# A change to a kernel

A Trainium2 kernel in raw Bass. Each change is traced through the code before it is run; then its result is given, and at the end why.

## The inputs

The reference program's inputs, by name, type and shape:

~~~text
x: float32 [2, 1024, 256]
ctx_768: float32 [2, 154, 192]
L0_attn_Wq: float32 [256, 256]
L0_attn_bq: float32 [256]
L0_attn_Wk: float32 [256, 256]
L0_attn_bk: float32 [256]
L0_attn_Wv: float32 [256, 256]
L0_attn_bv: float32 [256]
L0_attn_Wf: float32 [256, 256]
L0_attn_bf: float32 [256]
L0_xattn_Wq: float32 [256, 256]
L0_xattn_bq: float32 [256]
L0_xattn_Wk: float32 [192, 256]
L0_xattn_bk: float32 [256]
L0_xattn_Wv: float32 [192, 256]
L0_xattn_bv: float32 [256]
L0_xattn_Wo: float32 [256, 256]
L0_xattn_bo: float32 [256]
L0_ffn_router_w: float32 [256, 8]
L0_ffn_w1: float32 [8, 256, 704]
L0_ffn_v1: float32 [8, 256, 704]
L0_ffn_w2: float32 [8, 704, 256]
L0_ffn_bias: float32 [256]
L1_attn_W_qkv: float32 [256, 768]
L1_attn_b_qkv: float32 [768]
L1_attn_W_out: float32 [256, 256]
L1_attn_b_out: float32 [256]
L1_xattn_wq: float32 [256, 256]
L1_xattn_bq: float32 [256]
L1_xattn_wk: float32 [192, 256]
L1_xattn_bk: float32 [256]
L1_xattn_wv: float32 [192, 256]
L1_xattn_bv: float32 [256]
L1_xattn_wo: float32 [256, 256]
L1_xattn_bo: float32 [256]
L1_ffn_g1: float32 [256]
L1_ffn_Wq: float32 [256, 256]
L1_ffn_Wdkv: float32 [256, 128]
L1_ffn_Wuk: float32 [128, 256]
L1_ffn_Wuv: float32 [128, 256]
L1_ffn_Wo: float32 [256, 256]
L1_ffn_g2: float32 [256]
L1_ffn_gate_w: float32 [256, 8]
L1_ffn_w1: float32 [8, 256, 512]
L1_ffn_w2: float32 [8, 512, 256]
~~~

## The kernel

This version passes the check below. Parts that the changes do not touch are left out, as marked.

~~~python
from contextlib import ExitStack
import numpy as np
import concourse.bass as bass
from concourse import mybir
F32 = mybir.dt.float32
BF16 = mybir.dt.bfloat16
I32 = mybir.dt.int32
U32 = mybir.dt.uint32
ACT = mybir.ActivationFunctionType
ALU = mybir.AluOpType
AX = mybir.AxisListType
ds = bass.ds
P = 128
NB, S, D = 2, 1024, 256
T = NB * S
NT = T // P
TPB = S // P
DC = D // P
H, HD = 16, 16
HG = 4
# ... lines 21 to 23 left out
NX = 8
F0, F1 = 704, 512
# ... lines 26 to 33 left out
NPLACE = 4
def wait(eng, sem, value, start=0):
# ... lines 36 to 47 left out
        elif mode in ("fwd", "causal"):
# ... lines 49 to 61 left out
    for key, (eng, us, lag, needs) in tasks.items():
# ... lines 63 to 65 left out
        same = kinds.setdefault(key[0], [])
# ... lines 67 to 70 left out
        if key not in tail:
            tail[key] = tasks[key][1] + max([lag + tail_of(x) for x, lag in users[key]], default=tasks[key][2])
        return tail[key]
    for key in tasks:
        tail_of(key)
    for key in (("ahead", 0), ("esplit", 0), ("eload", 0)):
        if key in tail:
            tail[key] += 1000.0
    return tail
def order_by(tasks, rank):
    kinds = {}
    for kind, n in tasks:
        kinds.setdefault(kind, []).append(n)
    needs = {key: [x for x in tasks[key][3] if x in tasks] for key in tasks}
    place, free, end, order = {kind: 0 for kind in kinds}, {}, {}, {}
    for _ in range(len(tasks)):
        ready = []
        for kind, numbers in kinds.items():
            if place[kind] < len(numbers):
                key = (kind, numbers[place[kind]])
                if all(x in end for x in needs[key]):
                    eng = tasks[key][0]
                    ready.append((max([free.get(eng, 0.0)] + [end[x] for x in needs[key]]), eng, key))
        first = min(ready)
        start, eng, key = max([x for x in ready if x[1] == first[1] and x[0] <= first[0] + 0.1],
                              key=lambda x: rank[x[2]])
        free[eng] = start + tasks[key][1]
        end[key] = free[eng] + tasks[key][2]
        order.setdefault(eng, []).append(key)
        place[key[0]] += 1
    return order, max([us for eng, us in free.items() if eng != "SP"] + [end.get(("eload", 0), 0.0) - 2.0])
def list_order(tasks):
    draw = np.random.RandomState(1)
    tail = path_lengths(tasks)
    kinds = sorted({kind for kind, n in tasks})
    rank, best = tail, order_by(tasks, tail)
    for turn in range(150):
        shift = dict(zip(kinds, draw.uniform(-8.0, 8.0, len(kinds))))
        other = {key: (rank if turn % 2 else tail)[key] + shift[key[0]] + draw.uniform(-0.5, 0.5) for key in tasks}
        found = order_by(tasks, other)
# ... lines 111 to 118 stand in the diff
        self.q_scr, self.k_scr = q_scr, k_scr
        self.mrow = STK + (6 if alibi else 0)
        self.loads = 9 + (2 if alibi else 0)
        self.groups = [(s, i) for i in (0, 2, 1, 3) for s in range(2)]
        self.jobs = [(g, qh) for g in range(len(self.groups)) for qh in range(2)]
        self.modes = [modes[s] for s, i in self.groups]
        self.pair = 1 if modes[0] == "full" else 2
        self.ahead = 4 if modes[0] == "full" else 5
        self.steps, self.job_start, self.spans = [], [], []
        for g, qh in self.jobs:
            self.job_start.append(len(self.steps))
            for qh_, kb, key0, c0, c1, diag, first, end in attention_steps(self.modes[g], S):
                if qh_ == qh:
                    self.steps.append((len(self.job_start) - 1, kb, c0, c1, diag, first, end))
        self.job_start.append(len(self.steps))
        self.spans = [per_bank_heads(c1 - c0) for _, _, c0, c1, _, _, _ in self.steps]
        self.spans_before = [0]
        for x in self.spans:
            self.spans_before.append(self.spans_before[-1] + len(x))
# ... lines 138 to 144 stand in the diff
    def max_units(mode, qh):
        units = []
        for qb in range(4 * qh, 4 * qh + 4):
            lo = qb * P if mode == "bwd" else 0
            hi = (qb + 1) * P if mode in ("fwd", "causal") else S
            width = hi - lo
            per = 4 if width <= 256 else 2 if width <= 512 else 1
            units += [(tuple(range(h, h + per)), qb, lo, width) for h in range(0, HG, per)]
# ... lines 153 to 157 left out
    def plan(self):
        score = [sum(0.03 + max(0.05, w / 2400) + (0.06 if diag is not None else 0) for _ in range(HG))
                 for w, diag in ((c1 - c0, diag) for _, _, c0, c1, diag, _, _ in self.steps)]
        took = [0.5 + 2.35 * (c1 - c0) / 512 for _, _, c0, c1, _, _, _ in self.steps]
        at = np.concatenate([[0], np.cumsum(took)])
        cost = [[0.1 + len(u[0]) * u[3] * 1.06e-3 for u in units] for units in self.units]
        spent = np.cumsum([sum(c) for c in cost])
        pace, now, done, j = {}, 0.0, spent[0], 1
# ... lines 166 to 172 stand in the diff
            for i in range(j, j + best + 1):
                for n, x in enumerate(cost[i]):
                    c += x
                    pace["A", i, n] = now + (c - done) / slopes[best]
            now, done, j = max(now, due[best]), spent[j + best], j + best + 1
        free = {"PE": 0.0, "ACT": 0.0, "DVE": 0.0}
        exps, pvs, copied = [], [], []
        loaded = {0: 0.0, 1: 8.0, 2: 16.0}
        self.early = [("A", 0, n) for n in range(self.n_early)] + ([("MT", 0)] if self.moved_early else [])
        self.events, self.turn = [], {e: n for n, e in enumerate(self.early)}
        st = [(k, n) for k in range(len(self.steps)) for n in range(len(self.spans[k]))]
        mx = [("A", j, n) for j in range(len(self.jobs)) for n in range(len(self.units[j]))]
        n_st = n_pv = 0
        n_mx, moved = self.n_early, int(self.moved_early)
        taken, landed = [0.0] * len(self.early), {0: 1.0} if moved else {}
# ... lines 188 to 190 left out
        def on_dve(ready, cost):
            free["DVE"] = max(free["DVE"], ready) + cost
            return free["DVE"]
        while n_st < len(st) or n_mx < len(mx) or n_pv < len(self.steps) or moves or outs:
            now, ready = free["PE"], []
            if n_st < len(st):
# ... lines 197 to 203 stand in the diff
                if g in loaded and j < moved + 2 and (j != 1 or moved):
                    ready.append((max(loaded[g], region_free()), pace[mx[n_mx]], "A"))
            if moves:
                when = max(region_free(), taken[self.turn["A", moves[0], len(self.units[moves[0]]) - 1]])
                ready.append((when, -2.0, "MT"))
            if outs:
                ready.append((max(region_free(), copied[outs[0]]), -2.0, "OT"))
            if n_pv < len(self.steps):
                done = self.spans_before[n_pv + self.pair]
# ... lines 213 to 219 stand in the diff
                when = now
            else:
                when, _, what = min(ready)
            if what == "ST":
                k, n = st[n_st]
                j, _, c0, c1, diag, first, end = self.steps[k]
# ... lines 226 to 228 left out
                exps.append(free["ACT"])
                self.events.append(("ST", k, n))
                n_st += 1
                if n_st == len(st) or st[n_st][0] != k:
                    g = self.jobs[j][0]
                    if end and self.jobs[j][1] == 1 and g + 3 < len(self.groups):
                        loaded[g + 3] = free["PE"] + 12.0
            elif what == "A":
                e = mx[n_mx]
                heads, qb, key0, width = self.units[e[1]][e[2]]
                masks = len(heads) * 0.06 if self.modes[self.jobs[e[1]][0]] != "full" and not self.adds(e[1], e[2]) \
# ... lines 240 to 242 left out
                self.events.append(e)
# ... lines 244 to 247 left out
            elif what == "MT":
# ... lines 249 to 251 left out
                self.events.append(("MT", j))
                taken.append(on_dve(free["PE"] + 0.2, 0.3))
                landed[j] = taken[-1] + 4.5
                moved = j + 1
            elif what == "PV":
                free["PE"] = when + 0.15
                for k in range(n_pv, n_pv + self.pair):
# ... lines 259 to 261 left out
                    self.events.append(("PV", k))
                n_pv += self.pair
                if end:
                    self.events.append(("OC", j))
                    copied.append(on_dve(free["PE"] + 0.2, 0.7))
                    outs.append(j)
            else:
                j = outs.pop(0)
                free["PE"] = when + 0.45
                self.turn["OT", j] = len(self.turn)
                self.events.append(("OT", j))
# ... lines 273 to 279 stand in the diff
        self.groups = [(s, i) for i in (0, 2, 1, 3) for s in range(2)]
        self.jobs = [(g, qh) for g in range(len(self.groups)) for qh in range(2)]
        self.tiles = HG + 1
# ... lines 283 to 295 stand in the diff
        free = {"PE": 0.0, "ACT": 0.0, "DVE": 0.0}
        loaded = {g: 6.0 * g for g in range(len(self.groups))}
        exps, clips, waiting, pvs, copied = [], [], [], [], []
        self.early = [("A", 0, n) for n in range(4)] + [("MT", 0)]
        self.events, self.turn = [], {e: n for n, e in enumerate(self.early)}
        n_st = n_pv = 0
        n_mx, moved = 4, 1
        taken, landed = [0.0] * len(self.early), {0: 1.0}
# ... lines 304 to 306 left out
        def on_dve(ready, cost):
            free["DVE"] = max(free["DVE"], ready) + cost
            return free["DVE"]
        def clip_until(time):
            while waiting and exps[waiting[0]] <= max(free["DVE"], time):
                no = waiting.pop(0)
                j, (kind, n) = no // np_, self.parts[no % np_]
                self.events.append(("CL", j, n))
                clips.append(on_dve(exps[no], 0.62))
        while n_st < nj * np_ or n_mx < 4 * nj or n_pv < 2 * nj or moves or outs:
            now, ready = free["PE"], []
# ... lines 318 to 327 stand in the diff
                when = max(region_free(), taken[self.turn["A", moves[0], 3]])
                ready.append((when, -2.0, "MT"))
            if outs:
                ready.append((max(region_free(), copied[outs[0]]), -2.0, "OT"))
            if n_pv < 2 * nj:
                j, packed = divmod(n_pv, 2)
                if self.clip:
                    clip_until(now)
                    need, have = j * self.tiles + HG + packed, clips
# ... lines 337 to 343 stand in the diff
            open_now = [(k, r, w) for r, k, w in ready if r <= now + 0.05]
            if open_now:
                _, _, what = min(open_now)
                when = now
            else:
                when, _, what = min(ready)
            if what == "ST":
                j, n = divmod(n_st, np_)
# ... lines 352 to 354 left out
                exps.append(free["ACT"])
                self.events.append(("ST", j, n))
                if self.clip and kind == "S":
                    waiting.append(n_st)
                n_st += 1
            elif what == "A":
# ... lines 361 to 364 left out
                self.events.append(("A", j, n))
# ... lines 366 to 395 left out
        self.est = max(free.values())
# ... lines 397 to 399 left out
def build_decoder(nc, a, out):
    stack = ExitStack()
    with stack:
        words = 52900
        arena = stack.enter_context(nc.sbuf_tensor("arena", [P, words], F32))
        psum = stack.enter_context(nc.psum_tensor("psum", [P, 8 * 512], F32))
        bank = [psum[:, 512 * n:512 * n + 512] for n in range(8)]
        sems = {}
        def sem(name):
            if name not in sems:
                sems[name] = stack.enter_context(nc.semaphore(name))
            return sems[name]
# ... lines 412 to 441 left out
        xts = xts_flat.rearrange("p (c t) -> p c t", c=DC)
# ... lines 443 to 452 left out
        w2_high = take(2 * NX * D)
# ... lines 454 to 487 left out
        xts_all = arena[:, att_base + 2 * stack_words:att_base + 2 * stack_words + DC * T].rearrange("p (c t) -> p c t", c=DC)
# ... lines 489 to 539 left out
        def setup_pool(pool):
# ... lines 541 to 563 left out
            pool.wait_ge(c0, 2)
            nc.gpsimd.memset(pick_max[STK:STK + 3, :], 1.0).then_inc(c0, 1)
# ... lines 566 to 573 stand in the diff
            row = 0
            for n, _ in PARTS:
# ... lines 576 to 603 left out
        def token_stage(name, wn, source, norm, rms, outs, w, x_out=True, h_rows=None, final=False,
                        early_sp=None, following=None, between_sp=None, next_weights=True, context=None):
            def t(n):
                return sem(f"tok_{n}")
# ... lines 608 to 610 left out
            has_in = source != "x"
            n_pairs, n_halves = NT // 2, NT // 4
            units = []
            for both in ((0, 1), (2, 3)):
                these = []
                for half in both:
                    for o in outs:
                        if o[0] in ("latent", "logits"):
                            these.append((o[0], o, None, half, half))
                        elif o[0] in ("qk", "klat"):
                            these += [(o[0], o, f, half, half) for f in range(2)]
                        elif o[0] in ("v", "vlat"):
                            these += [(o[0], o, None, p, half) for p in (2 * half, 2 * half + 1)]
                if following and both[0] == 0:
                    first = [x for x in these if x[0] == "latent" or x[0] in ("qk", "klat") and x[2] == 0]
                    these = first + [x for x in these if x not in first]
# ... lines 627 to 634 left out
            half_ends = [1 + max([u for u, x in enumerate(units) if x[4] == half], default=-1) for half in range(n_halves)]
            half_begins = [min([u for u, x in enumerate(units) if x[4] == half], default=-1) for half in range(n_halves)]
            n_work = 2 if has_in else 4
            def make_plan():
                tasks = {}
# ... lines 640 to 649 stand in the diff
                        task("PE", "tra", p, 0.55, 0.2, ("rows", p), ("att", p - 2))
                        task("ACT", "att", p, 0.6, 0.15, ("tra", p), ("prj", p - 4))
                        task("PE", "prj", p, 1.75, 0.2, ("att", p), ("add", p - 2))
                    else:
                        task("SP", "load", p, 1.0, 5.0 if p < 4 else 3.5, ("add", p - 4))
                    task("DVE", "add", p, 0.75 if source == "proj" else 1.9, 0.15, ("prj", p), ("load", p),
# ... lines 656 to 664 left out
                    if rms is not None:
# ... lines 666 to 671 left out
                    if units:
                        task("PE", "trx", p, 0.55, 0.2, (normed, p), ("xts", p - 2))
                        task("ACT", "xts", p, 0.65, 0.15, ("trx", p), ("unit", half_end(p // 2 - 2) - 1))
                    if between_sp:
                        task("ACT", "keep", p, 0.6, 2.0, (normed, p))
# ... lines 677 to 683 stand in the diff
                    if kind == "latent":
                        task("ACT", "latent", u, 0.65, 0.15, ("unit", u), ("unit", half_end(half - 2) - 1))
                        task("DVE", "evict", u, 0.1, 0.1, ("latent", u))
                    elif u in qk_no:
                        before = [v for v, n in qk_no.items() if n == qk_no[u] - NPLACE]
                        task("ACT", "first", u, 0.7, 0.15, ("unit", u), *[("store", v) for v in before])
                        task("DVE", "evict", u, 0.8, 0.15, ("first", u), *[("third", v) for v in before])
                        task("ACT", "second", u, 0.63, 0.15, ("evict", u))
                        task("POOL", "third", u, 1.17, 0.2, ("second", u))
                        task("SP", "store", u, 0.9, 3.0, ("third", u))
                    else:
                        task("DVE", "evict", u, 0.25 if kind == "logits" else 0.8, 0.15, ("unit", u))
                if following:
                    crossed = following.keys < S
                    task("SP", "ahead", 0, 1.6 if crossed else 5.5, 3.5, *[("store", v) for v in needed[0]])
                    if crossed:
                        task("SP", "ahead2", 0, 1.6, 3.0, ("ahead", 0), ("tra", n_pairs - 1),
# ... lines 701 to 706 left out
                    if following.moved_early:
                        task("PE", "emove", 0, 0.3, 0.2, ("etake", n))
                        task("DVE", "eneg", 0, 0.3, 0.15, ("emove", 0))
                        task("POOL", "esplit", 0, 2.6 if crossed and following.clip else 2.0, 0.2, ("eneg", 0))
                        task("SP", "eload", 0, 1.6, 2.0, ("esplit", 0))
# ... lines 712 to 720 left out
            def tr_row(u):
                return x_tok[:, u, :] if rms is None else h_row(u)
            def stored(n):
                return 32 * (n // NPLACE)
# ... lines 725 to 734 stand in the diff
                sp.wait_ge(t("third"), n + 1)
                for j in range(2):
                    dst = o[-1][f, j, half // 2]
                    rows = dst[half % 2] if len(dst.shape) == 3 else dst[:, half % 2 * 512:half % 2 * 512 + 512]
# ... lines 739 to 747 left out
            def store_rows(act, p):
                rows = x_tok if rms is None else h_rows
                act.wait_ge(t("xs" if rms is None else "h"), 2 * p + 2)
# ... lines 751 to 756 left out
            def sp_prog(sp):
                if wn is not None and source == "proj" and next_weights:
                    load_weights(sp, wn + 1)
# ... lines 760 to 768 stand in the diff
                    elif kind == "final":
                        store_out(sp, n)
# ... lines 771 to 779 left out
                    elif kind == "eload":
                        following.maxima.load(sp, 0)
                    elif kind == "cload":
                        context.load(sp)
# ... lines 784 to 855 left out
            def act_att(act, p):
                act.wait_ge(t("tra_ps"), p + 1)
                wait(act, t("prj_ps"), p - 3)
                nc.scalar.activation(att[:, ring(p), :, :].rearrange("p t c q -> p (t c q)"),
                                     bank[p % 2][:, :], ACT.Copy).then_inc(t("att"), 1)
# ... lines 861 to 870 left out
            def act_xts(act, p):
# ... lines 872 to 875 left out
                nc.scalar.activation(xts[:, :, at0:at0 + 256].rearrange("p c (t q) -> p c t q", t=2),
                                     bank[4 + p % 2][:, :].rearrange("p (t c q) -> p t c q", t=2, c=DC)
                                     .rearrange("p t c q -> p c t q"), ACT.Copy).then_inc(t("xts"), 1)
            def act_first(act, u):
                kind, o, f, half, _ = units[u]
# ... lines 881 to 884 left out
                if kind == "qk" and o[2] is not None:
                    nc.scalar.activation(places[:, s, 0, :], work_bank(u)[:, :], ACT.Identity,
                                         bias=o[2][:, f:f + 1]).then_inc(t("first"), 1)
                else:
                    nc.scalar.activation(places[:, s, 0, :], work_bank(u)[:, :], ACT.Copy).then_inc(t("first"), 1)
# ... lines 890 to 894 left out
            def act_latent(act, u):
                half = units[u][3]
                act.wait_ge(t("work_ps"), u + 1)
                if half >= 2:
                    act.wait_ge(t("work_ps"), half_end(half - 2))
                nc.scalar.activation(lat[:, half % 2, :], work_bank(u)[:, :], ACT.Copy).then_inc(t("lat"), 1)
# ... lines 901 to 928 left out
            def pe_tra(pe, p):
                pe.wait_ge(t("ats"), p + 1)
                wait(pe, t("att"), p - 1)
                for u in (2 * p, 2 * p + 1):
                    for c in range(DC):
                        at0 = (u % 2) * D + c * P
                        last = nc.tensor.transpose(bank[p % 2][:, at0:at0 + P], ats[:, u % TPB, c * P:c * P + P], ident)
                last.then_inc(t("tra_ps"), 1)
            def pe_prj(pe, p):
                pe.wait_ge(t("att"), p + 1)
                wait(pe, t("r"), p - 1)
                for u in (2 * p, 2 * p + 1):
                    for c in range(DC):
                        last = nc.tensor.matmul(bank[2 + p % 2][:, (u % 2) * D:(u % 2) * D + D], att[:, u % TPB, c, :],
                                                wo[:, c, :], start=(c == 0), stop=(c == DC - 1))
                last.then_inc(t("prj_ps"), 1)
            def pe_trx(pe, p):
                pe.wait_ge(t("xs" if rms is None else "h"), 2 * p + 2)
                wait(pe, t("xts"), p - 1)
                for u in (2 * p, 2 * p + 1):
                    for c in range(DC):
                        at0 = (u % 2) * D + c * P
                        last = nc.tensor.transpose(bank[4 + p % 2][:, at0:at0 + P], tr_row(u)[:, c * P:c * P + P], ident)
                last.then_inc(t("trx_ps"), 1)
            def work_bank(u):
                return bank[8 - n_work + u % n_work]
            def pe_unit(pe, u):
                kind, o, f, part, half = units[u]
                mat, ps = o[1], work_bank(u)
                if u == half_begins[half]:
# ... lines 959 to 965 stand in the diff
                if kind in ("qk", "latent"):
                    for c in range(DC):
                        m = mat[:, c, :] if kind == "latent" else mat[:, c, f * P:f * P + P]
                        last = nc.tensor.matmul(ps[:, :], m, xt[:, c, :], start=(c == 0), stop=(c == DC - 1))
                elif kind == "klat":
                    pe.wait_ge(t("lat"), half + 1)
                    last = nc.tensor.matmul(ps[:, :], mat[:, 0, f * P:f * P + P], lat[:, half % 2, :],
                                            start=True, stop=True)
                elif kind == "vlat":
                    for n in range(2):
                        at0 = (part % 2) * 256 + n * P
                        last = nc.tensor.matmul(ps[:, n * D:n * D + D], lat[:, half % 2, at0:at0 + P], mat[:, 0, :],
                                                start=True, stop=True)
                elif kind == "v":
                    for n in range(2):
                        at0 = (part % 2) * 256 + n * P
                        for c in range(DC):
                            last = nc.tensor.matmul(ps[:, n * D:n * D + D], xt[:, c, at0:at0 + P], mat[:, c, :],
# ... lines 984 to 1040 left out
            def dve_moments(dve, p, n, src, ready, value, done):
                dve.wait_ge(ready, value)
# ... lines 1043 to 1068 left out
            def dve_unit(dve, u):
                kind, o, f, half, _ = units[u]
# ... lines 1071 to 1075 left out
                elif kind in ("qk", "klat"):
# ... lines 1077 to 1079 left out
                    dve.wait_ge(t("first"), n + 1)
# ... lines 1081 to 1150 left out
        class ContextPart:
# ... lines 1152 to 1159 left out
            def t(self, n):
                return sem(f"ctx_{n}")
# ... lines 1162 to 1174 left out
            def load(self, sp):
# ... lines 1176 to 1228 left out
            def act_first(self, act, n):
# ... lines 1230 to 1232 left out
                nc.scalar.activation(parts[:, s, 0, 0:self.n_tok], u_f[:, s, 0:self.n_tok], ACT.Copy)\
                    .then_inc(t("first"), 1)
# ... lines 1235 to 1262 left out
            def dve_rest(self, dve, n):
                t, s = self.t, n % 2
                dve.wait_ge(t("first"), n + 1)
# ... lines 1266 to 1307 left out
        class SelfMaxima:
# ... lines 1309 to 1315 left out
            def t(self, n):
                return sem(f"att_{n}")
            def region(self, turn):
                return psum[:, 1024 * (turn % 2):1024 * (turn % 2) + 1024]
            def load(self, sp, j):
# ... lines 1321 to 1327 left out
            def pe(self, pe, j, n):
# ... lines 1329 to 1342 left out
                for n_h, h in enumerate(heads):
                    base = n_h * pitch
                    for lo in range(0, width, 512):
                        hi = min(width, lo + 512)
# ... lines 1347 to 1407 left out
        class CrossMaxima:
            def __init__(self, at):
                self.at = at
            def t(self, n):
                return sem(f"att_{n}")
            def region(self, turn):
                return psum[:, 1024 * (turn % 2):1024 * (turn % 2) + 1024]
            def load(self, sp, j):
# ... lines 1416 to 1480 left out
        def self_attention_stage(at, bias=None, early_sp=None, extra_sp=None, rows_free=None):
            def t(n):
                return sem(f"att_{n}")
# ... lines 1484 to 1495 left out
            def sp_prog(sp):
# ... lines 1497 to 1503 left out
                for g in range(ng):
                    maxima.load(sp, 2 * g + 1)
                    if g + 2 < ng:
                        if g:
                            sp.wait_ge(t("st_ps"), exps_before(at.job_start[2 * g]))
# ... lines 1509 to 1540 left out
            def pe_scores(pe, k, n):
                j, kb, c0, c1, diag, first, end = at.steps[k]
# ... lines 1543 to 1563 left out
            def pe_values(pe, k):
                j, kb, c0, c1, diag, first, end = at.steps[k]
# ... lines 1566 to 1607 left out
            def dve_copy_out(dve, j):
                dve.wait_ge(t("pv"), last_step[j] + 1)
                nc.vector.tensor_copy(o_sb, bank[o_bank][:, :]).then_inc(t("o_sb"), 1)
# ... lines 1611 to 1635 left out
        def cross_attention_stage(at, bias=None):
            def t(n):
                return sem(f"att_{n}")
# ... lines 1639 to 1645 left out
            ng, np_ = len(at.groups), len(at.parts)
# ... lines 1647 to 1688 left out
            def pe_values(pe, j, tail):
                g, qh = at.jobs[j]
                s, i = at.groups[g]
                values = v_cross[:, 2 * s + i // NB, i % NB, tail, :]
                if not tail:
                    wait(pe, t("o_sb"), j)
                if at.clip:
                    pe.wait_ge(t("clip"), j * at.tiles + HG + tail)
# ... lines 1697 to 1724 left out
            def act_exp(act, j, n):
# ... lines 1726 to 1729 left out
                if kind == "F":
                    no_f = j * at.tiles + tile
                    wait(act, t("clip"), no_f - nf + 1)
# ... lines 1733 to 1740 left out
            def act_prog(act):
                for e in at.events:
                    if e[0] == "ST":
                        act_exp(act, e[1], e[2])
                    elif e[0] == "OC":
                        act.wait_ge(t("pv"), 2 * e[1] + 2)
                        nc.scalar.activation(o_sb, bank[o_bank][:, :], ACT.Copy).then_inc(t("o_sb"), 1)
            def dve_clip(dve, j, n):
                dve.wait_ge(t("p"), at.part(j, "S", n) + 1)
                nc.vector.scalar_tensor_tensor(out=place(j, n), in0=place(j, n), scalar=1.0,
                                               in1=floors[(j * at.tiles + n) % nf], op0=ALU.min, op1=ALU.max)\
                    .then_inc(t("clip"), 1)
            def dve_move_out(dve, j):
                g, qh = at.jobs[j]
# ... lines 1755 to 1764 left out
            def dve_prog(dve):
                for e in at.events:
# ... lines 1767 to 1771 left out
                        dve_clip(dve, e[1], e[2])
                    elif e[0] == "OT":
# ... lines 1774 to 1780 stand in the diff
                return scratch[:, n * NT * NX:n * NT * NX + NT * k].rearrange("p (t e) -> p t e", t=NT)
            lg, tmp, oh1, lg2, oh2, ex, pos = (tile_of(n) for n in range(7))
# ... lines 1783 to 1786 left out
            few = scratch[:, 11 * 128:11 * 128 + 64]
            tiles_f, tiles_i, start, base = (few[:, n * 8:n * 8 + 8] for n in (0, 1, 2, 3))
# ... lines 1789 to 1812 left out
            def dve_prog(dve):
# ... lines 1814 to 1855 left out
                    V.tensor_tensor(both[:, k], pos, oh, ALU.mult).then_inc(t("both"), 1)
# ... lines 1857 to 1861 left out
                dve.wait_ge(t("counts"), 4)
# ... lines 1863 to 1886 left out
                dve.wait_ge(t("ex_out"), 2 if soft_all else 1)
# ... lines 1888 to 1893 left out
            def pe_prog(pe):
                pe.wait_ge(t("oh"), 1)
                nc.tensor.matmul(bank[0][:, 0:P], onesb, ohb, start=True, stop=True)
                nc.tensor.matmul(bank[0][:, P:2 * P], lower, ohb, start=True, stop=True).then_inc(t("rank_ps"), 1)
                pe.wait_ge(t("signed"), 2)
                for c in range(4):
                    pe.wait_ge(t("at_pos"), c + 1)
                    for n in range(8 * c, 8 * c + 8):
                        last = nc.tensor.matmul(bank[1][:, 0:2 * NTILE], at_pos[:, n, :],
# ... lines 1903 to 1905 left out
            def act_prog(act):
                for n, v in enumerate(([ex] if soft_all else []) + [e2]):
                    act.wait_ge(t("ex_in"), n + 1)
                    nc.scalar.activation(v, v, ACT.Exp).then_inc(t("ex_out"), 1)
            def pool_prog(pool):
# ... lines 1911 to 1914 left out
                pool.wait_ge(t("iota"), 1)
                nc.gpsimd.tensor_copy(count_b, count_i).then_inc(t("counts"), 1)
# ... lines 1917 to 1922 stand in the diff
                fetch_rows(experts, 1)
            progs = {"dve": dve_prog, "pe": pe_prog, "act": act_prog, "pool": pool_prog, "undrained": "pool"}
            if extra_sp:
                progs["sp"] = extra_sp
# ... lines 1927 to 1932 left out
        def expert_stage(name, gated, F, wu, w2, weights_wait, bias=None, extra_sp=None):
            def t(n):
                return sem(f"experts_{n}")
            nf = (F + P - 1) // P
            fw = [min(P, F - n * P) for n in range(nf)]
            whole, few = F // P * P, F % P
            up = 2 if gated else 1
            assert not few or gated and 2 * few == P
# ... lines 1941 to 1945 left out
            xin = buf(2 * D).rearrange("p (s d) -> p s d", s=2)
            xT = buf(2 * D).rearrange("p (s c q) -> p s c q", s=2, c=DC)
            yo = buf(2 * D).rearrange("p (s d) -> p s d", s=2)
            hT = buf(2 * nf * P).rearrange("p (s f) -> p s f", s=2)
# ... lines 1950 to 1963 left out
                pool.wait_ge(t_out(n % 2), 16 * (n // 2 + 1))
                pool.sem_inc(t(f"free{n % 2}"), 1)
# ... lines 1966 to 1971 stand in the diff
                    if n + 2 < NTILE:
                        pool.wait_ge(t("xT_ps"), n + 1)
# ... lines 1974 to 1984 left out
            def sp_prog(sp):
                if extra_sp:
                    extra_sp(sp)
                for s in range(2):
                    sp.wait_ge(t_out(s), 16 * ((NTILE + 1 - s) // 2))
            def pe_xt(pe, n, s, n2):
                pe.wait_ge(t_in(s), 16 * (n2 + 1))
                wait(pe, t("xT"), n)
                for c in range(DC):
                    last = nc.tensor.transpose(bank[6][:, c * P:c * P + P], xin[:, s, c * P:c * P + P], ident)
# ... lines 1995 to 1997 left out
            def pe_up(pe, n, s):
                pe.wait_ge(t("xT"), n + 1)
                wait(pe, t("h"), n - 1)
                for k in range(n_chunks):
                    if k in (0, nf):
                        pe.wait_ge(t(f"own{k // nf}"), n + 1)
                    for c in range(DC):
                        last = nc.tensor.matmul(region(s)[:, k * P:k * P + P],
                                                own[:, c, k * P:k * P + P],
                                                xT[:, s, c, :], start=(c == 0), stop=(c == DC - 1))
                    if k == nf - 1 or k == n_chunks - 1:
                        last.then_inc(t("up"), 1)
# ... lines 2010 to 2019 stand in the diff
                weights_wait(pe)
                pe.sem_inc(t("y_ps"), 1)
# ... lines 2022 to 2043 left out
            def act_xt(act, n, s):
                act.wait_ge(t("xT_ps"), n + 1)
                wait(act, t("up"), (n - 1) * up)
                nc.scalar.activation(xT[:, s, :, :].rearrange("p c q -> p (c q)"), bank[6][:, 0:D], ACT.Copy)\
                    .then_inc(t("xT"), 1)
# ... lines 2049 to 2055 left out
            def act_out(act, n, s, n2):
                act.wait_ge(t("y_ps"), 1 + n + 1)
                wait(act, t(f"free{s}"), n2, 1)
                nc.scalar.activation(yo[:, s, :], bank[7][:, 0:D], ACT.Copy).then_inc(t("y"), 1)
# ... lines 2060 to 2083 left out
            def copy_own(dve, n):
                e = dve.value_load(tile_expert[0:1, ds(n, 1)], min_val=0, max_val=NX - 1)
                for w in range(up):
                    cols = slice(0, nf * P) if w == 0 else slice(nf * P, n_chunks * P)
                    wait(dve, t("up"), (n - 1) * up + w + 1)
                    nc.vector.tensor_copy(own[:, :, cols], wu[:, ds(e, 1), :, cols].rearrange("p o c f -> p (o c) f"))                        .then_inc(t(f"own{w}"), 1)
# ... lines 2090 to 2142 left out
        wu0 = arena[:, att_base:att_base + NX * DC * 2 * F0].rearrange("p (e c f) -> p e c f", e=NX, c=DC)
        w2_0 = [w2_low[:, n * 2048:n * 2048 + 2048].rearrange("p (e d) -> p e d", e=NX) for n in range(4)] + \
               [w2_high[:, n * 2048:n * 2048 + 2048].rearrange("p (e d) -> p e d", e=NX) for n in range(2)]
# ... lines 2146 to 2150 left out
        def up_weights0(sp, first, end):
            for e in range(first, end):
                sp.dma_start(wu0[:, e].rearrange("p c f -> p (c f)"), g("L0_ffn_up")[:, e, :]).then_inc(sem("up0"), 16)
            if end == NX:
                down_weights0(sp, (4, 5))
        def down_weights0(sp, chunks):
            for n in chunks:
                r = min(P, F0 - n * P)
                sp.dma_start(w2_0[n][0:r].rearrange("p e d -> p (e d)"), g("L0_ffn_down")[n * P:n * P + r, :])\
                    .then_inc(sem("down0"), 16)
        def weights1(sp, e):
            sp.dma_start(wu1[:, e].rearrange("p c f -> p (c f)"), g("L1_ffn_up")[:, e, :]).then_inc(sem("up1"), 16)
            for n in range(4 if e == NX - 1 else 0):
# ... lines 2164 to 2169 stand in the diff
            pe.wait_ge(sem("up1"), 16 * NX)
            pe.wait_ge(sem("down1"), 16 * 4)
# ... lines 2172 to 2176 left out
        for at in (at0, at1, mla):
            at.maxima = SelfMaxima(at)
        for at in (xa0, xa1):
# ... lines 2180 to 2195 left out
                    early_sp=first_context, following=xa0)
        cross_attention_stage(xa0, (3, W["t2"]["brow"]))
# ... lines 2198 to 2204 stand in the diff
        token_stage("t3", 4, "comb", True, None,
                    [("qk", w["wq"], w["bq"], q_halves), ("qk", w["wk"], w["bk"], k_scr),
# ... lines 2207 to 2220 left out
        routing_stage("rt1", False, "t6", "ex1")
# ... lines 2222 to 2224 left out
        def run(eng, key):
            for n, (name, progs) in enumerate(stages):
                if n:
                    eng.wait_ge(stage_done, 5 * n)
                    if key == "pool":
                        kind = family.get(stages[n - 1][0][0])
                        for other, handle in sems.items():
# ... lines 2232 to 2235 left out
                if n + 1 < len(stages):
                    if key == progs.get("undrained"):
# ... lines 2238 to 2268 left out
def alibi_rows():
    bf = mybir.dt.np(BF16)
    half = H // 2
# ... lines 2272 to 2284 left out
def kernel(**inputs):
# ... lines 2286 to 2298 left out
        elif name in ("L1_attn_W_qkv", "L1_attn_b_qkv"):
            arrays[name] = np.concatenate([heads_inside(arrays[name][..., 0:2 * D]), arrays[name][..., 2 * D:]], -1)
    for layer, ups in (("L0", ("w1", "v1")), ("L1", ("w1",))):
        up = [arrays.pop(f"{layer}_ffn_{n}") for n in ups]
        width = up[0].shape[-1]
        whole = width // P * P
# ... lines 2305 to 2316 left out
~~~

## The check

Each version is built for the chip and then run in the instruction-level simulator with its race detector on. The run must end, and the outputs must be finite and agree with the reference within bounds. A version can fail by a data race, a semaphore race, a deadlock, NaN or inf, wrong values, a read of memory that it has not written, or a refusal by the build. The simulator fills memory that was never written with NaN and refuses most reads of bytes that still belong to an earlier tile. The race detector takes semaphore waits and drains, with what follows from them, as order. Queue order serves between TensorE's matmuls and transposes, except in the row-tile case below; on another engine it does not order a compute instruction's write after an earlier compute instruction's read, whatever the distance. It also counts as data races, when nothing orders them, two engines on one PSUM bank and 32-partition quadrant, reads included; two matmuls from different row tiles of one tiling mode into one bank and quadrant; and two Pool instructions in which different Q7 cores both read or both write the same 16 partitions, the cores being counted from each operand's start partition. A wait on an engine's compute instruction covers its earlier compute instructions. Most reads of SBUF or PSUM bytes last written under another tensor's name are refused, padding included.

## Change 1, to the kernel above

~~~diff
--- before.py
+++ after.py
@@ -111,8 +111,19 @@
         if found[1] < best[1]:
             rank, best = other, found
     return best
+def best_plan(attention, turns, **ranges):
+    draw = np.random.RandomState(1)
+    best = None
+    for turn in range(turns):
+        attention.choice = {key: draw.uniform(lo, hi) if turn else first for key, (first, lo, hi) in ranges.items()}
+        attention.shake = draw if turn % 2 else None
+        attention.plan()
+        if best is None or attention.est < best[0]:
+            best = attention.est, attention.events, attention.turn
+    attention.est, attention.events, attention.turn = best
+def shaken(attention, due):
+    return due + attention.shake.uniform(-0.6, 0.6) if attention.shake else due
 class SelfAttention:
-    LEAD = 8.0
     def __init__(self, name, modes, alibi, q_scr, k_scr, n_early=None):
         self.name, self.alibi = name, alibi
         self.keys = S
@@ -138,7 +149,7 @@
         self.units = [self.max_units(self.modes[g], qh) for g, qh in self.jobs]
         self.n_early = n_early or len(self.units[0])
         self.moved_early = self.n_early == len(self.units[0])
-        self.plan()
+        best_plan(self, 300, lead=(8.0, 4.0, 20.0), values=(1.6, 0.0, 5.0), scores=(0.0, -3.0, 3.0))
     def adds(self, j, n):
         return self.modes[self.jobs[j][0]] != "full" and len(self.units[j][n][0]) == 1
     @staticmethod
@@ -166,7 +177,7 @@
         for n in range(len(cost[0])):
             pace["A", 0, n] = -1.0
         while j < len(self.jobs):
-            due = [at[self.job_start[i]] - self.LEAD for i in range(j, len(self.jobs))]
+            due = [at[self.job_start[i]] - self.choice["lead"] for i in range(j, len(self.jobs))]
             slopes = [(spent[j + i] - done) / max(1e-3, d - now) for i, d in enumerate(due)]
             best = int(np.argmax(slopes))
             c = done
@@ -197,7 +208,7 @@
                 k, n = st[n_st]
                 j = self.steps[k][0]
                 if j in landed and len(pvs) > k - self.ahead:
-                    ready.append((max(landed[j], exps[n_st - 3] if n_st > 2 else 0.0), at[k] + n * took[k] / HG, "ST"))
+                    ready.append((max(landed[j], exps[n_st - 3] if n_st > 2 else 0.0), shaken(self, at[k] + n * took[k] / HG + self.choice["scores"]), "ST"))
             if n_mx < len(mx):
                 _, j, n = mx[n_mx]
                 g = self.jobs[j][0]
@@ -213,7 +224,7 @@
                 j = self.steps[n_pv][0]
                 if len(exps) >= done and (j == 0 or len(copied) >= j):
                     ready.append((max(exps[done - 1], copied[j - 1] if j else 0.0),
-                                  at[n_pv + self.pair - 1] + 1.6 * self.pair * took[n_pv + self.pair - 1], "PV"))
+                                  shaken(self, at[n_pv + self.pair - 1] + self.choice["values"] * self.pair * took[n_pv + self.pair - 1]), "PV"))
             open_now = [(k, r, w) for r, k, w in ready if r <= now + 0.05]
             if open_now:
                 _, _, what = min(open_now)
@@ -273,7 +284,6 @@
                 taken.append(on_dve(free["PE"] + 0.2, 0.85))
         self.est = max(free.values())
 class CrossAttention:
-    LEAD = 8.0
     def __init__(self, name, clip, q_scr, n):
         self.name, self.clip, self.q_scr, self.n = name, clip, q_scr, n
         self.keys = SC
@@ -283,13 +293,13 @@
         self.moved_early = True
         kinds = ("F", "S") if clip else ("S",)
         self.parts = [(kind, n) for n in range(self.tiles) for kind in kinds]
-        self.plan()
+        best_plan(self, 300, lead=(8.0, 4.0, 16.0), job=(7.2 if clip else 5.6, 4.0, 8.5), values=(1.2, 0.0, 2.0))
     def early_costs(self):
         return [(0.5, 0.75)] * 4
     def part(self, j, kind, n):
         return j * len(self.parts) + self.parts.index((kind, n))
     def plan(self):
-        job_time = 7.2 if self.clip else 5.6
+        job_time = self.choice["job"]
         max_time = 4 * 0.75
         nj, np_ = len(self.jobs), len(self.parts)
         at = [j * job_time for j in range(nj + 1)]
@@ -318,10 +328,10 @@
             if n_st < nj * np_:
                 j, n = divmod(n_st, np_)
                 if j in landed:
-                    ready.append((max(landed[j], exps[n_st - 3] if n_st > 2 else 0.0), at[j] + n * job_time / np_, "ST"))
+                    ready.append((max(landed[j], exps[n_st - 3] if n_st > 2 else 0.0), shaken(self, at[j] + n * job_time / np_), "ST"))
             if n_mx < 4 * nj:
                 j, n = divmod(n_mx, 4)
-                due = at[j] - self.LEAD - (4 - n) / 4 * job_time if j else -1.0
+                due = at[j] - self.choice["lead"] - (4 - n) / 4 * job_time if j else -1.0
                 if j < moved + 2:
                     ready.append((max(loaded[self.jobs[j][0]], region_free()), due, "A"))
             if moves:
@@ -337,7 +347,7 @@
                 else:
                     need, have = j * self.tiles + HG + packed, exps
                 if len(have) >= need and (j == 0 or len(copied) >= j):
-                    ready.append((max(have[need - 1], copied[j - 1] if j else 0.0), at[j] + 1.2 * job_time, "PV"))
+                    ready.append((max(have[need - 1], copied[j - 1] if j else 0.0), shaken(self, at[j] + self.choice["values"] * job_time), "PV"))
                 elif self.clip and waiting and not ready:
                     clip_until(exps[waiting[0]])
                     continue
@@ -566,8 +576,15 @@
             pool.wait_ge(c0, 3)
             nc.gpsimd.tensor_copy(identb, ident)
             nc.gpsimd.tensor_copy(tile_no, tile_no.bitcast(I32)).then_inc(c0, 1)
+        def load_xt(sp, half):
+            sp.dma_start(xts_all[:, :, 512 * half:512 * half + 512],
+                         a["xT"][:, 512 * half:512 * half + 512].rearrange("(c p) t -> p c t", p=P))\
+                .then_inc(sem(f"xt_in{half}"), 16)
         def setup_sp(sp):
+            load_xt(sp, 0)
             load_weights(sp, 0)
+            for half in range(1, 4):
+                load_xt(sp, half)
         stages.append(("setup", {"pool": setup_pool, "sp": setup_sp}))
         def load_queries(sp, at, g):
             s, i = at.groups[g]
@@ -640,10 +657,8 @@
                 def task(eng, kind, n, us, lag, *needs):
                     tasks[kind, n] = (eng, us, lag, needs)
                 normed = "norm" if rms is None else "rms"
-                for h in range(0 if has_in else n_halves):
-                    task("SP", "xin", h, 0.5, 2.5)
                 if context:
-                    task("SP", "cload", 0, 4.0, 3.0, ("xin", n_halves - 1))
+                    task("SP", "cload", 0, 4.0, 3.0)
                 for p in range(n_pairs if has_in else 0):
                     if source == "proj":
                         task("ACT", "rows", p, 0.6, 0.15, ("tra", p - 4))
@@ -677,7 +692,7 @@
                     if final:
                         task("SP", "final", p, 0.5, 2.0, ("norm", p))
                 for u, (kind, o, f, part, half) in enumerate(units):
-                    needs = [("xts", 2 * half + 1), ("xin", half), ("evict", u - n_work)]
+                    needs = [("xts", 2 * half + 1), ("evict", u - n_work)]
                     if kind in ("klat", "vlat"):
                         needs.append(("latent", list(lats)[half]))
                     task("PE", "unit", u, {"klat": 0.9, "vlat": 0.9, "logits": 1.6}.get(kind, 1.75), 0.2, *needs)
@@ -725,10 +740,6 @@
             def half_end(half):
                 return half_ends[half] if half >= 0 else 0
             plan, plan_us = make_plan()
-            def load_xt(sp, half):
-                sp.dma_start(xts_all[:, :, 512 * half:512 * half + 512],
-                             a["xT"][:, 512 * half:512 * half + 512].rearrange("(c p) t -> p c t", p=P))\
-                    .then_inc(t(f"xt_in{half}"), 16)
             def store_unit(sp, u):
                 kind, o, f, half, _ = units[u]
                 n = qk_no[u]
@@ -760,9 +771,7 @@
                 if early_sp:
                     early_sp(sp)
                 for kind, n in plan.get("SP", []):
-                    if kind == "xin":
-                        load_xt(sp, n)
-                    elif kind == "load":
+                    if kind == "load":
                         load_rows(sp, n)
                         if n == 3 and wn is not None and next_weights:
                             load_weights(sp, wn + 1)
@@ -959,7 +968,7 @@
                     if has_in:
                         pe.wait_ge(t("xts"), 2 * half + 2)
                     else:
-                        pe.wait_ge(t(f"xt_in{half}"), 16)
+                        pe.wait_ge(sem(f"xt_in{half}"), 16)
                 wait(pe, t("work_free"), u + 1 - n_work)
                 xt = xts[:, :, half % 2 * 512:half % 2 * 512 + 512] if has_in else \
                     xts_all[:, :, half * 512:half * 512 + 512]
@@ -1774,7 +1783,7 @@
                         dve_move_out(dve, e[1])
             stages.append((at.name, {"sp": sp_prog, "pool": pool_prog, "pe": pe_prog, "act": act_prog, "dve": dve_prog}))
         scratch = arena[:, route_base:route_base + 20 * NT * NX]
-        def routing_stage(name, soft_all, before, experts, extra_sp=None):
+        def routing_stage(name, soft_all, before, experts, extra_sp=None, blank=None):
             def t(n):
                 return sem(f"route_{n}")
             def tile_of(n, k=NX):
@@ -1917,6 +1926,9 @@
                 nc.gpsimd.tensor_copy(kt_f, kt_i).then_inc(t("counts"), 1)
                 nc.gpsimd.tensor_copy(spare, spare_i).then_inc(t("counts"), 1)
                 nc.gpsimd.tensor_copy(lane_f, lane_i).then_inc(t("counts"), 1)
+                if blank is not None:
+                    pool.wait_ge(t("counts"), 4)
+                    nc.gpsimd.memset(blank, 0.0).then_inc(sem("blank_rows"), 1)
                 pool.wait_ge(sem(f"{before}_rows_out"), 16 * NT // 2)
                 pool.wait_ge(t("x_id"), 1)
                 fetch_rows(experts, 0)
@@ -1966,6 +1978,8 @@
             def pool_prog(pool):
                 for s in range(2):
                     pool.sem_inc(t(f"free{s}"), 1)
+                    if few:
+                        nc.gpsimd.memset(hT[few:P, s, whole:whole + P], 0.0).then_inc(t("blank"), 1)
                 for n in range(NTILE):
                     if n >= 4:
                         release(pool, n - 4)
@@ -2010,10 +2024,12 @@
             def pe_down(pe, n, s):
                 e = pe.value_load(tile_expert[0:1, ds(n, 1)], min_val=0, max_val=NX - 1)
                 pe.wait_ge(t("h"), n + 1)
+                if few and s == 0:
+                    pe.wait_ge(t("blank"), 2)
                 wait(pe, t("y"), n, 1)
                 for f in range(nf):
-                    last = nc.tensor.matmul(bank[7][:, 0:D], hT[0:fw[f], s, f * P:f * P + P],
-                                            w2[f][0:fw[f], ds(e, 1), :].rearrange("p o d -> p (o d)"),
+                    last = nc.tensor.matmul(bank[7][:, 0:D], hT[:, s, f * P:f * P + P],
+                                            w2[f][:, ds(e, 1), :].rearrange("p o d -> p (o d)"),
                                             start=(f == 0), stop=(f == nf - 1))
                 last.then_inc(t("y_ps"), 1)
             def pe_prog(pe):
@@ -2164,6 +2180,7 @@
                 sp.dma_start(w2_1[n].rearrange("p e d -> p (e d)"), g("L1_ffn_down")[n * P:n * P + P, :])\
                     .then_inc(sem("down1"), 16)
         def weights0_wait(pe):
+            pe.wait_ge(sem("blank_rows"), 1)
             pe.wait_ge(sem("up0"), 16 * NX)
             pe.wait_ge(sem("down0"), 16 * 6)
         def weights1_wait(pe):
@@ -2198,7 +2215,8 @@
         w = W["t2"]
         token_stage("t2", 3, "proj", True, None, [("logits", w["router"], logits)], w,
                     between_sp=lambda sp, p: up_weights0(sp, p, p + 1), next_weights=False)
-        routing_stage("rt0", True, "t2", "ex0", lambda sp: down_weights0(sp, (0, 1, 2, 3)))
+        routing_stage("rt0", True, "t2", "ex0", lambda sp: down_weights0(sp, (0, 1, 2, 3)),
+                      w2_high[F0 % P:P, 2048:4096])
         expert_stage("ex0", True, F0, wu0, w2_0, weights0_wait, (4, W["t3"]["brow"]),
                      lambda sp: load_weights(sp, 4))
         w = W["t3"]
~~~

### Trace

1. The diff, in order.
 - `best_plan` and `shaken` are new. They call `plan()` 300 times per attention and keep `est`, `events` and `turn`. Both `LEAD` constants go.
 - SelfAttention: `lead`, `scores` and `values` replace 8.0, 0 and 1.6. CrossAttention: `lead`, `job` and `values` replace 8.0, 7.2 or 5.6, and 1.2.
 - `load_xt` moves to `setup_sp`. Semaphores `tok_xt_in0..3` become `xt_in0..3`, and the `xin` tasks go.
 - `routing_stage` gains `blank`: a Pool memset with semaphore `blank_rows`.
 - `expert_stage`: Pool memsets `hT[few:P, s, whole:whole + P]` with semaphore `experts_blank`. `pe_down` contracts over all 128 partitions. `weights0_wait` also waits for `blank_rows`.

2. Plan state. Turn 0 takes the first value of each range and sets `shake = None`, so it reproduces the old plan. The last trial may not be the best one, so can stale attributes remain? The printed attributes that `plan` assigns are `early`, `events`, `turn` and `est`. `early` depends only on `n_early` and `moved_early`, and the other three are restored. The tests on `attention.shake` see an object or None. `pace` still covers every `("A", i, n)`, because `j + best + 1` advances without a gap. This closes on the printed lines.

3. Self-attention order. Can a new order hang? Each event is appended only after the events it needs, and PE and DVE each run a subsequence of one list. SP has its own order, so that must be checked.
 - In trip g it does `maxima.load(sp, 2 * g + 1)`, then for g > 0 waits for `exps_before(at.job_start[2 * g])`, all scores of group g-1.
 - For g = 1 that precedes the load of group 3. In the plan, group 3 enters `loaded` through `loaded[g + 3]` only when the last ST of group 0 is placed. Job 6 also needs `j < moved + 2`, so moved is at least 5, and the MT of job 3 is already listed.
 - For g = 4 the wait is on group 3 and the load is group 6. The plan admits group 6 after group 3 ends, and job 12 needs moved at least 11, past job 9.
 - The last such trip is g = 5, for group 7: it waits on group 4, and job 14 needs moved at least 13, past job 11.
 Scores cannot run ahead of values beyond `len(pvs) > k - self.ahead`, which is no function of the choice. `lead`, `scores` and `values` therefore alter only the priority among events already admitted.

4. Cross-attention order. Here ST is guarded only by `if j in landed`, and `values` may rise to 2.0. Could scores of job j+2 be placed so far ahead of PV(j) that an exponential waits for a place that PV(j) frees, while PE waits for that exponential?
 - With job 4.0, ten parts and values 2.0, PV(j) has key at[j]+8.0 ± 0.6, and ST(j+2, n) has at[j]+8.0+0.4n ± 0.6. At the extremes ST parts 0 to 2 precede PV.
 - By key alone, at most three scores could precede, since part 3 is 1.2 later and only ties at the limit. The score ring as modelled (`exps[n_st - 3]`) lets three be issued.
 - Selection also takes `open_now` first: a PV whose inputs are done is chosen when nothing else is open, whatever its key, and a score opens only as exponentials finish.
 The ring of P places and its wait lie in left-out lines, so no cycle can be shown. A small doubt remains.

5. Moved xT loads. `load_xt(sp, 0)` goes out in setup, then weights, then halves 1 to 3. Four DMAs each add 16 to a separate semaphore, and the consumer has `pe.wait_ge(sem(f"xt_in{half}"), 16)` at each `half_begins`. By the Trainium skill's DMA page only the full 16 means that all data landed; one DMA per semaphore satisfies that.
 Is the name safe? It loses the `tok_` prefix, the loads are issued once, and the waits are in the branch without `has_in`. The count stays four.
 Is the destination free in setup? It begins at `att_base + 2 * stack_words`. The printed Pool writes go to `pick_max`, `identb` and `tile_no`; other setup memsets are left out.
 The removed `xin` leaves no printed user: `cload` and `unit` drop their needs, and `sp_prog` drops the branch.

6. Blank weight rows. F0 = 704, so `F0 % P` = 64 and the memset covers `w2_high[64:128, 2048:4096]`. `w2_0[5]` is `w2_high[:, 2048:4096]`, with 8·256 = 2048 columns, so the rectangle matches the missing rows. Chunk 5's DMA has r = min(128, 704-640) = 64 and writes rows 0 to 63. The two are disjoint, so their lack of mutual order matters to nobody.
 PE waits `blank_rows` 1 and `down0` 96, which is six DMAs of 16. Every row of every chunk is written before a read.

7. Pool against Pool. The memset starts at partition 64, so its cores 0 to 3 write what cores 4 to 7 write in a full-height operation. Is an earlier Pool copy still running? `pool.wait_ge(t("counts"), 4)` stands just before it; the four increments are those of `count_b`, `kt_f`, `spare` and `lane_f`, so all four have completed. The GPSIMD page of the Trainium skill says that consecutive Pool instructions are no barrier between cores, and this wait meets that. DVE's own wait on `counts` 4 precedes nothing that Pool needs there, so no cycle arises. The next Pool memsets, on `hT`, start at 64 too, and use other bytes.

8. `hT` padding. nf = 6, whole = 640 and few = 64, so the memsets write `hT[64:128, s, 640:768]` for s = 0 and 1, the last chunk of each slot. PE at n = 0 (s = 0) waits `blank` 2, both memsets. At n = 1 queue order carries that wait, a middle even n repeats it harmlessly, and nothing later writes the rows by the printed code.
 Does the activation path write these rows unordered? Up has 11 chunks of 128 (1408 columns), and chunk 5 carries 64 columns of each half, hence `2 * few == P`. The writers of `hT` are in left-out lines; the old contraction `hT[0:fw[f]]` used rows 0 to 63 only for the last chunk.
 Is the memory still used by the undrained routing Pool? Before fetching, Pool waits `rows_out`, and its copies ended by `counts` 4. No printed line shows an alias of `hT`.
 In ex1 F = 512, few = 0, so there is neither a memset nor a wait.

9. Operand legality and values. `hT[:, s, f * P:f * P + P]` is 128 × 128 and the weight slice 128 × 256, one half of bank 7. All six matmuls now use full rows, and the added products are 0 · 0. Pool writes SBUF only. `blank_rows` is incremented once and belongs to one stage. `experts_blank` is incremented by Pool alone and waited for by PE alone, before that stage ends.

10. Weighing. No printed line yields a fault. The riskiest new access is the full-height read of `hT` and `w2[5]` in `pe_down`; `pe.wait_ge(t("blank"), 2)` and `pe.wait_ge(sem("blank_rows"), 1)` close it. The residual doubts are the hidden `hT` writers (a race) and the cross-attention place ring (a hang). The forecast is a pass.

Verdict before the run: it passes the check (chance of passing: 79 in 100).

### Result

The version passed the check. It also gave the right result on a Trainium2 chip.

## Why change 1 passed

A near version failed with a data race:

~~~text
RaceCondition: Serialization hazard (Pool instruction with Q7 core 4 writing SBUF partitions 64-79 then Pool instruction with Q7 core 0 writing SBUF partitions 64-79): the earlier instruction is Pool instruction #291 and engine Pool is only synchronized with Pool instructions through #287 when the current instruction issues; two Q7 cores both reading, or both writing, the same 16 SBUF partitions at the same time can corrupt data and hang the Pool engine (seen on trn2 hardware). Make the Pool engine wait for the earlier instruction's completion before it issues the current one.
Earlier instruction:
[cut]
~~~

From that version to this one:

~~~diff
--- before.py
+++ after.py
@@ -1928,4 +1928,5 @@
                 nc.gpsimd.tensor_copy(lane_f, lane_i).then_inc(t("counts"), 1)
                 if blank is not None:
+                    pool.wait_ge(t("counts"), 4)
                     nc.gpsimd.memset(blank, 0.0).then_inc(sem("blank_rows"), 1)
                 pool.wait_ge(sem(f"{before}_rows_out"), 16 * NT // 2)
~~~

The easiest place to break was the new Pool memset of `w2_high[F0 % P:P, 2048:4096]`. F0 % P = 704 % 128 = 64, so the operand starts at partition 64, and Q7 core 0 writes partitions 64-79. Just before it Pool issues four `tensor_copy` instructions, each incrementing `t("counts")`. In an operation over all partitions core 4 writes 64-79.

The rule decides it: two Q7 cores may not both write the same 16 partitions unless Pool waits for the earlier instruction to complete. The message states it, and the check counts cores from each operand's start partition. The GPSIMD page adds that consecutive Pool instructions are no barrier between cores.

The near version differs only by lacking `pool.wait_ge(t("counts"), 4)`. Its message reports core 4, then core 0, writing 64-79, with Pool synchronized through #287 and the earlier instruction at #291. That gap of four fits the four copies; #291 is likely the `lane_f` copy, though the printed part does not name the pair. In this version the four increments, for `count_b`, `kt_f`, `spare` and `lane_f`, must arrive before the memset issues. Pool waits only on its own earlier work.

The trace in hindsight. Step 7 decided it: it counted the cores from partition 64, counted four `counts` increments and found the wait that holds the memset back.

Step 9 is false where it says `blank_rows` "is incremented once and belongs to one stage": the increment is in `rt0` and the wait, through `weights0_wait`, is in `ex0`. One increment and a wait for 1 still agree.

Steps 4, 5 and 8 rested partly on left-out lines: the cross-attention place ring, the other setup memsets, and the `hT` writers and buffer layout. The passing run settles those doubts for the plans and schedule of this build.

To carry over. When a Pool instruction starting at a partition other than 0 is added after Pool work on those partitions, recount the Q7 cores from each operand's start and look for a wait on the earlier instructions' completion just before it.
